# A change to a kernel

A Trainium2 kernel in Tile for eight cores. Each change is traced through the code before it is run; then its result is given, and at the end why.

## The inputs

From the reference program:

~~~python
kernel_name = 'mk_seq_preln_d1_jaxref_r8_4159b4'
~~~

The reference program's inputs, by name, type and shape, before any split over the cores:

~~~text
L0_attn_x: bfloat16 [8, 256, 256]
L0_attn_log_decay: bfloat16 [16]
L0_attn_Wq: bfloat16 [256, 256]
L0_attn_Wk: bfloat16 [256, 256]
L0_attn_Wv: bfloat16 [256, 256]
L0_attn_Wo: bfloat16 [256, 256]
L0_attn_Wg1: bfloat16 [256, 16]
L0_attn_Wg2: bfloat16 [16, 256]
L0_attn_norm_w: bfloat16 [256]
L0_ffn_router_w: bfloat16 [256, 8]
L0_ffn_gate_w: bfloat16 [8, 256, 512]
L0_ffn_up_w: bfloat16 [8, 256, 512]
L0_ffn_down_w: bfloat16 [8, 512, 256]
~~~

## The kernel

This version passes the check below.

~~~python
import concourse.bass as bass
from concourse import mybir
BF = mybir.dt.bfloat16
F32 = mybir.dt.float32
F16 = mybir.dt.float16
I32 = mybir.dt.int32
AF = mybir.ActivationFunctionType
ALU = mybir.AluOpType
AX = mybir.AxisListType
EPS = 1e-5
BIG = 16384.0
GROUP = [list(range(8))]
def input_shard_spec():
    return {"L0_attn_x": (("core_a", "core_b", "hbm"), None, None)}
def kernel(tc, ins, outs):
    nc = tc.nc
    V, S, G, T = nc.vector, nc.scalar, nc.gpsimd, nc.tensor
    out = outs[0]
    i = {k[3:]: v for k, v in ins.items()}
    with tc.sbuf_pool(name="sb", bufs=1) as sb, tc.psum_pool(name="ps", bufs=8) as pp, tc.manual_schedule():
        def st(shape, dt, name):
            return sb.tile(shape, dt, name=name)
        def pt(dt=F32):
            return pp.tile([128, 512 if dt == F32 else 1024], dt, name="ps", tag="ps")
        x = st([128, 2, 256], BF, "x")
        nc.sync.dma_start(out=x[:], in_=i["attn_x"][0].rearrange("(a p) d -> p a d", p=128))
        ldb = st([128, 16], BF, "ldb")
        nc.scalar.dma_start(out=ldb[:], in_=i["attn_log_decay"][:][None, :].broadcast_to([128, 16]))
        def wload(eng, name, cols):
            t = st([128, 2, cols], BF, "w_" + name)
            eng.dma_start(out=t[:], in_=i[name].rearrange("(k p) e -> p k e", p=128))
            return t
        wq = wload(nc.sync, "attn_Wq", 256)
        wk = wload(nc.sync, "attn_Wk", 256)
        wv = st([128, 2, 272], BF, "wv")
        nc.sync.dma_start(out=wv[:, :, 0:256], in_=i["attn_Wv"].rearrange("(k p) e -> p k e", p=128))
        nc.sync.dma_start(out=wv[:, :, 256:272], in_=i["attn_Wg1"].rearrange("(k p) e -> p k e", p=128))
        wg2 = st([48, 256], BF, "wg2")
        g1s = st([48, 256], BF, "g1s")
        G.memset(wg2[:], 0.0)
        G.memset(g1s[:], 0.0)
        for r in (0, 32):
            nc.sync.dma_start(out=wg2[r : r + 16, :], in_=i["attn_Wg2"][:, :])
        wo = wload(nc.sync, "attn_Wo", 256)
        rw = wload(nc.sync, "ffn_router_w", 8)
        nw16 = st([128, 2], BF, "nw16")
        nc.sync.dma_start(out=nw16[:], in_=i["attn_norm_w"].rearrange("(a p) -> p a", a=2))
        gw = st([128, 8, 2, 512], BF, "gw")
        uw = st([128, 8, 2, 512], BF, "uw")
        dw = st([128, 8, 4, 256], BF, "dw")
        for e in range(8):
            nc.sync.dma_start(out=gw[:, e], in_=i["ffn_gate_w"][e].rearrange("(k p) f -> p k f", p=128))
            nc.sync.dma_start(out=uw[:, e], in_=i["ffn_up_w"][e].rearrange("(k p) f -> p k f", p=128))
            nc.sync.dma_start(out=dw[:, e], in_=i["ffn_down_w"][e].rearrange("(k p) f -> p k f", p=128))
        small = dict(allow_small_or_imprecise_dtypes=True)
        onesb = st([128, 512], BF, "onesb")
        V.memset(onesb[:], 1.0)
        scr = st([128, 2], F32, "scr")
        V.memset(scr[:], 0.0)
        def table(func):
            S.activation(scr[:, 1:2], scr[:, 0:1], func)
        def warm(n, cols=512):
            p = pt()
            for _ in range(n):
                T.matmul(p[:, 0:cols], lhsT=onesb[:, 0:128], rhs=onesb[:, 0:cols], start=True, stop=True)
        table(AF.Exp)
        warm(3)
        onesf = st([128, 128], F32, "onesf")
        V.memset(onesf[:], 1.0)
        meanw = st([128, 128], BF, "meanw")
        V.memset(meanw[:], 1.0 / 256.0)
        blk = st([128, 8, 16], F32, "blk")
        V.memset(blk[:], 1.0)
        mhalf = st([128, 2], F32, "mhalf")
        V.memset(mhalf[:], -0.5)
        epst = st([128, 2], F32, "epst")
        V.memset(epst[:, 0:1], EPS)
        V.memset(epst[:, 1:2], EPS * 306.25)
        idb = st([128, 128], BF, "idb")
        G.affine_select(out=idb[:], in_=onesb[:, 0:128], pattern=[[-1, 128]], compare_op=ALU.is_equal, fill=0.0, base=0, channel_multiplier=1)
        dif = st([128, 32], F32, "dif")
        G.iota(dif[:], pattern=[[4, 32]], base=0, channel_multiplier=-1, **small)
        V.tensor_scalar(dif[:], dif[:], -3.0, None, ALU.max)
        c03 = st([128, 4], F32, "c03")
        G.iota(c03[:], pattern=[[1, 4]], base=0, channel_multiplier=0, **small)
        c41 = st([128, 32], F32, "c41")
        G.iota(c41[:], pattern=[[4, 32]], base=1, channel_multiplier=0, **small)
        for c, b in ((1, 0), (-1, 15)):
            G.affine_select(out=blk[:], in_=blk[:], pattern=[[-16 * c, 8], [0, 16]], compare_op=ALU.is_ge, fill=0.0, base=b, channel_multiplier=c)
        idf = st([128, 128], F32, "idf")
        ktz = st([128, 2, 8, 32], F32, "ktz")
        G.memset(ktz[:].rearrange("p a b c -> p (a b c)"), 0.0)
        G.affine_select(out=idf[:], in_=onesf[:], pattern=[[-1, 128]], compare_op=ALU.is_equal, fill=0.0, base=0, channel_multiplier=1)
        vz = st([128, 2, 2, 8, 32], F32, "vz")
        V.memset(vz[:].rearrange("p a b c d -> p (a b c d)"), 0.0)
        xt = st([128, 2, 256], BF, "xt")
        pxt = pt(BF)
        for k in range(2):
            for t in range(2):
                T.transpose(pxt[:, 256 * k + 128 * t : 256 * k + 128 * t + 128], x[:, t, 128 * k : 128 * k + 128], idb[:])
        S.copy(xt[:].rearrange("p a b -> p (a b)"), pxt[:, 0:512])
        def ln_var(srcs, nm):
            mv = st([128, 2, 2], F32, "mv" + nm)
            bs = [st([128, 6], F32, f"bs{nm}{t}") for t in range(2)]
            for t in range(2):
                V.bn_stats(bs[t][:], srcs[t])
            for t in range(2):
                V.bn_aggr(mv[:, t], bs[t][:])
            return mv
        mv1 = ln_var([x[:, 0], x[:, 1]], "1")
        rstd = st([128, 2], F32, "rstd")
        V.tensor_scalar(rstd[:], mv1[:, :, 1], EPS, None, ALU.add)
        ee = st([128, 648], F32, "ee")
        dpa = [ee[:, 0:256].rearrange("p (a b) -> p a b", a=8), ee[:, 320:576].rearrange("p (a b) -> p a b", a=8)]
        dqa = ee[:, 256:320].rearrange("p (a b) -> p a b", a=16)
        qa = ee[:, 576:640].rearrange("p (a b) -> p a b", a=2)
        qb = ee[:, 640:648].rearrange("p (a b) -> p a b", a=2)
        def outer(eng, dst, l, r):
            n, m = dst.shape[1], dst.shape[2]
            eng.tensor_tensor(dst, l.unsqueeze(2).broadcast_to([128, n, m]), r.unsqueeze(1).broadcast_to([128, n, m]), ALU.mult)
        ldm = st([128, 2, 8], F32, "ldm")
        ldc = st([128, 2], F32, "ldc")
        outer(G, dpa[0], ldb[:, 0:8], dif[:])
        G.tensor_tensor(ldm[:], ldb[:].rearrange("p (a b) -> p a b", a=2), blk[:, :, 0].unsqueeze(1).broadcast_to([128, 2, 8]), ALU.mult)
        outer(G, dqa, ldb[:], c03[:])
        G.tensor_tensor(rstd[:], rstd[:], mhalf[:], ALU.pow)
        S.activation(ee[:, 0:320], ee[:, 0:320], AF.Exp)
        outer(V, dpa[1], ldb[:, 8:16], dif[:])
        V.tensor_reduce(ldc[:], ldm[:], AX.X, ALU.add)
        outer(V, qa, ldc[:], c41[:])
        outer(V, qb, ldc[:], c03[:])
        S.activation(ee[:, 320:648], ee[:, 320:648], AF.Exp)
        warm(1)
        pmean = pt()
        for k in range(2):
            T.matmul(pmean[:, 0:256], lhsT=meanw[:], rhs=xt[:, k, :], start=(k == 0), stop=(k == 1))
        xc = st([128, 2, 256], F32, "xc")
        xhi = st([128, 2, 256], BF, "xhi")
        xlo = st([128, 2, 256], BF, "xlo")
        for k in range(2):
            V.tensor_tensor(xc[:, k], xt[:, k], pmean[:, 0:256], ALU.subtract)
            S.copy(xhi[:, k], xc[:, k])
        for k in range(2):
            V.tensor_tensor(xlo[:, k], xc[:, k], xhi[:, k], ALU.subtract)
        table(AF.Silu)
        warm(2)
        pR = pt()
        rb = st([128, 256], F32, "rb")
        for t in range(2):
            T.matmul(pR[:, 128 * t : 128 * t + 128], lhsT=rstd[:, t : t + 1].broadcast_to([128, 128]), rhs=idf[:], start=True, stop=True)
        V.tensor_copy(rb[:], pR[:, 0:256])
        par = st([128, 2], F32, "par")
        V.tensor_reduce(par[:, 0:1], blk[:, 0::2, 0:1].rearrange("p a b -> p (a b)"), AX.X, ALU.add)
        V.tensor_reduce(par[:, 1:2], blk[:, 1::2, 0:1].rearrange("p a b -> p (a b)"), AX.X, ALU.add)
        pq = [pt(), pt()]
        pk = [pt(), pt()]
        def proj_qk(h):
            n = 0
            for k in range(2):
                for xx in (xhi, xlo):
                    for dst, w in ((pq[h], wq), (pk[h], wk)):
                        T.matmul(dst[:, 0:256], lhsT=w[:, k, 128 * h : 128 * h + 128], rhs=xx[:, k, :], start=(n == 0), stop=(n == 3))
                    n += 1
        def proj_tok(dst, w, t):
            n = 0
            for k in range(2):
                for xx in (xhi, xlo):
                    T.matmul(dst, lhsT=xx[:, k, 128 * t : 128 * t + 128], rhs=w[:, k, :], start=(n == 0), stop=(n == 3))
                    n += 1
        proj_qk(0)
        proj_qk(1)
        qT = st([128, 2, 256], F32, "qT")
        ks = st([128, 2, 256], F32, "ks")
        kTm = [st([128, 2, 256], F32, f"kT{j}") for j in range(2)]
        def scale_qk(h):
            V.tensor_tensor(qT[:, h], pq[h][:, 0:256], rb[:], ALU.mult)
            V.tensor_tensor(ks[:, h], pk[h][:, 0:256], rb[:], ALU.mult)
        def silu_qk(h):
            S.activation(qT[:, h], qT[:, h], AF.Silu)
            for j in range(2):
                S.activation(kTm[j][:, h], ks[:, h], AF.Silu, scale=par[:, j : j + 1])
        dm = st([128, 16, 128], F32, "dm")
        def dm_mul(eng, g):
            eng.tensor_tensor(
                dm[:, 2 * g : 2 * g + 2].rearrange("p h (a b) -> p h a b", b=4),
                dpa[g // 4][:, 2 * (g % 4) : 2 * (g % 4) + 2].unsqueeze(3).broadcast_to([128, 2, 32, 4]),
                dqa[:, 2 * g : 2 * g + 2].unsqueeze(2).broadcast_to([128, 2, 32, 4]),
                ALU.mult,
            )
        def dm_sel(g):
            G.affine_select(out=dm[:, 2 * g : 2 * g + 2], in_=dm[:, 2 * g : 2 * g + 2], pattern=[[0, 2], [1, 128]], compare_op=ALU.is_ge, fill=0.0, base=0, channel_multiplier=-1)
        for g in range(4):
            dm_mul(G, g)
            dm_sel(g)
        scale_qk(0)
        silu_qk(0)
        scale_qk(1)
        silu_qk(1)
        for g in range(4, 8):
            dm_mul(V, g)
            dm_sel(g)
        pv = [pt(), pt()]
        proj_tok(pv[0][:, 0:272], wv, 0)
        scd = st([128, 16, 2, 128], F32, "scd")
        sc = {}
        def scores(h):
            sc[h] = [pt() for _ in range(4)]
            for j in range(2):
                for t in range(2):
                    for g in range(4):
                        T.matmul(
                            sc[h][g][:, 256 * j + 128 * t : 256 * j + 128 * t + 128],
                            lhsT=kTm[j][32 * g : 32 * g + 32, h, 128 * t : 128 * t + 128],
                            rhs=qT[32 * g : 32 * g + 32, h, 128 * t : 128 * t + 128],
                            start=True, stop=True, tile_position=(32 * g, 0),
                        )
        def decay(h, g, how):
            hd = 8 * h + 2 * g
            dmb = dm[:, hd : hd + 2].unsqueeze(2).broadcast_to([128, 2, 2, 128])
            s4 = sc[h][g][:].rearrange("p (j a b) -> p j a b", j=2, a=2)
            if how == "copy":
                S.copy(scd[:, hd : hd + 2], s4)
            elif how == "pool":
                G.tensor_tensor(scd[:, hd : hd + 2], scd[:, hd : hd + 2], dmb, ALU.mult)
            else:
                V.tensor_tensor(scd[:, hd : hd + 2], s4, dmb, ALU.mult)
        rx = st([128, 2, 272], BF, "rx")
        ro = st([128, 2, 264], F32, "ro")
        woT = st([128, 2, 256], BF, "woT")
        rcf = st([128, 2, 8], F32, "rcf")
        rm = st([128, 8], F32, "rm")
        blks = st([128, 8], F32, "blks")
        nwh = st([128, 2], F32, "nwh")
        og = st([128, 2, 256], F32, "og")
        sq = st([128, 2, 256], F32, "sq")
        on = st([128, 2, 256], F32, "on")
        rr = st([128, 2, 16], F32, "rr")
        rre = st([128, 2, 16, 16], F32, "rre")
        po = {}
        def o_T(h, *tt):
            if 0 in tt:
                po[h] = pt()
            for t in tt:
                if t == 1:
                    for g in range(4):
                        gs = slice(32 * g, 32 * g + 32)
                        T.matmul(po[h][gs, 128:256], lhsT=smk[gs, 32 * h : 32 * h + 32], rhs=qdT[gs, h], start=True, stop=False, tile_position=(32 * g, 32 * g), skip_group_check=True)
                for j in range(2):
                    for g in range(4):
                        T.matmul(
                            po[h][32 * g : 32 * g + 32, 128 * t : 128 * t + 128],
                            lhsT=vz[:, t, j, 4 * h + g, :],
                            rhs=scd[:, 8 * h + 2 * g + j, t],
                            start=(t == 0 and j == 0), stop=(j == 1), tile_position=(0, 32 * g), skip_group_check=True,
                        )
        def gate_o(h):
            V.scalar_tensor_tensor(og[:, h], th[:, 256 * h : 256 * h + 256], 1.0, po[h][:, 0:256], ALU.add, ALU.mult)
            S.activation(sq[:, h], og[:, h], AF.Square)
        def rms(h):
            pms = pt()
            for t in range(2):
                T.matmul(pms[:, 8 * t : 8 * t + 8], lhsT=sq[:, h, 128 * t : 128 * t + 128], rhs=blks[:], start=True, stop=True)
            V.tensor_scalar(rr[:, h], pms[:, 0:16], EPS, None, ALU.add)
            V.reciprocal(rr[:, h], rr[:, h])
            S.activation(rre[:, h], rr[:, h].unsqueeze(2).broadcast_to([128, 16, 16]), AF.Sqrt)
        def norm_o(h):
            prb = pt()
            for t in range(2):
                T.transpose(prb[:, 128 * t : 128 * t + 128], rre[:, h, 8 * t : 8 * t + 8].rearrange("p a b -> p (a b)"), idf[:])
            V.scalar_tensor_tensor(on[:, h], og[:, h], nwh[:, h : h + 1], prb[:, 0:256], ALU.mult, ALU.mult)
        def project(t, h):
            ts = slice(128 * t, 128 * t + 128)
            T.matmul(px[t][:, 0:264], lhsT=on[:, h, ts], rhs=ro[:, h, :], start=False, stop=(h == 1))
        scores(0)
        decay(0, 3, "copy")
        proj_tok(pv[1][:, 0:272], wv, 1)
        pkt = pt()
        proj_tok(pkt[:, 0:256], wk, 0)
        pr = pt()
        for k in range(2):
            T.matmul(pr[:, 0:8], lhsT=onesb[:, 0:128], rhs=rw[:, k, :], start=(k == 0), stop=(k == 1))
        decay(0, 0, "dve")
        g1 = st([128, 2, 16], F32, "g1")
        ktok = st([128, 16, 16], F32, "ktok")
        def silu_v(t):
            vv = pv[t][:, 0:256].rearrange("p (a j c) -> p j a c", a=8, j=2)
            for j in range(2):
                S.activation(vz[:, t, j, :, 16 * j : 16 * j + 16], vv[:, j], AF.Silu, scale=rstd[:, t : t + 1])
            S.activation(g1[:, t], pv[t][:, 256:272], AF.Copy, scale=rstd[:, t : t + 1])
        silu_v(0)
        S.activation(ktok[:], pkt[:, 0:256].rearrange("p (a b) -> p a b", a=16), AF.Silu, scale=rstd[:, 0:1])
        S.activation(rm[:], pr[:, 0:8], AF.Copy, scale=1.0 / 256.0)
        silu_v(1)
        decay(0, 1, "dve")
        decay(0, 2, "dve")
        decay(0, 3, "pool")
        scores(1)
        for j in range(2):
            V.tensor_tensor(ktz[:, j, :, 16 * j : 16 * j + 16], ktok[:, j::2, :], dm[:, j::2, 127:128].broadcast_to([128, 8, 16]), ALU.mult)
        qd = st([128, 2, 128], F32, "qd")
        G.tensor_tensor(
            qd[:].rearrange("p h (a b) -> p h a b", b=4), qa.unsqueeze(3).broadcast_to([128, 2, 32, 4]), qb.unsqueeze(2).broadcast_to([128, 2, 32, 4]), ALU.mult
        )
        pg1 = pt()
        for t in range(2):
            T.transpose(pg1[0:16, 128 * t : 128 * t + 128], g1[:, t], idf[:])
        S.copy(g1s[0:16], pg1[0:16, 0:256])
        decay(1, 3, "copy")
        decay(1, 0, "dve")
        V.tensor_tensor(g1s[32:48], pg1[0:16, 0:256], g1s[0:16], ALU.subtract)
        pkv = pt()
        for h in range(2):
            for g in range(4):
                for j in range(2):
                    T.matmul(
                        pkv[32 * g : 32 * g + 32, 32 * h : 32 * h + 32], lhsT=ktz[:, j, 4 * h + g, :], rhs=vz[:, 0, j, 4 * h + g, :],
                        start=(j == 0), stop=(j == 1), tile_position=(0, 32 * g), skip_group_check=True,
                    )
        smk = st([128, 64], F32, "smk")
        S.copy(smk[:], pkv[:, 0:64])
        o_T(0, 0)
        pg = pt()
        th = st([128, 512], F32, "th")
        for h in range(2):
            T.matmul(pg[:, 256 * h : 256 * h + 256], lhsT=wg2[:, 128 * h : 128 * h + 128], rhs=g1s[:], start=True, stop=True)
        S.activation(th[:], pg[:], AF.Tanh, scale=0.5)
        table(AF.Sqrt)
        qdT = st([128, 2, 128], F32, "qdT")
        V.tensor_tensor(qdT[:], qT[:, :, 128:256], qd[:], ALU.mult)
        decay(1, 3, "pool")
        decay(1, 1, "dve")
        decay(1, 2, "dve")
        G.memset(rx[:, 0, 128:256], 0.0)
        G.memset(rx[:, 1, 0:128], 0.0)
        G.tensor_copy(rx[:, 0, 0:128], idb[:])
        G.tensor_copy(rx[:, 1, 128:256], idb[:])
        G.tensor_tensor(rcf[:], rw[:], rm[:].unsqueeze(1).broadcast_to([128, 2, 8]), ALU.subtract)
        G.tensor_copy(rx[:, :, 256:264], rcf[:])
        G.tensor_tensor(rx[:, :, 264:272], rcf[:], rx[:, :, 256:264], ALU.subtract)
        G.tensor_copy(ro[:, :, 0:256], wo[:])
        o_T(0, 1)
        gate_o(0)
        pw = pt(BF)
        for e in range(2):
            for d in range(2):
                T.transpose(pw[:, 256 * e + 128 * d : 256 * e + 128 * d + 128], wo[:, d, 128 * e : 128 * e + 128], idb[:])
        o_T(1, 0, 1)
        S.copy(woT[:].rearrange("p a b -> p (a b)"), pw[:, 0:512])
        V.tensor_scalar(blks[:], blk[:, :, 0], 1.0 / 64.0, None, ALU.mult)
        V.tensor_scalar(nwh[:], nw16[:], 0.5, None, ALU.mult)
        gate_o(1)
        w8 = st([128, 8], F32, "w8")
        G.iota(w8[:], pattern=[[-1, 8]], base=8, channel_multiplier=0, **small)
        ut = st([128, 128], BF, "ut")
        G.affine_select(out=ut[:], in_=onesb[:, 0:128], pattern=[[1, 128]], compare_op=ALU.is_gt, fill=0.0, base=0, channel_multiplier=-1)
        eb = st([128, 8], BF, "eb")
        G.iota(eb[:], pattern=[[256, 8]], base=0, channel_multiplier=0, **small)
        G.affine_select(out=eb[:], in_=eb[:], pattern=[[0, 8]], compare_op=ALU.is_equal, fill=0.0, base=0, channel_multiplier=1)
        iov = st([128, 8, 64], F16, "iov")
        G.iota(iov[:], pattern=[[256, 8], [1, 64]], base=0, channel_multiplier=0, **small)
        thr = st([128, 8, 3], F32, "thr")
        G.iota(thr[:], pattern=[[0, 8], [64, 3]], base=64, channel_multiplier=0, **small)
        ovv = st([128, 8, 3], F32, "ovv")
        G.iota(ovv[:], pattern=[[256, 8], [64, 3]], base=64 - int(BIG), channel_multiplier=0, **small)
        ove = st([128, 8, 3], F32, "ove")
        G.iota(ove[:], pattern=[[1, 8], [0, 3]], base=0, channel_multiplier=0, **small)
        one24 = st([128, 24], F32, "one24")
        G.memset(one24[:], 1.0)
        rms(0)
        pwr = pt()
        for d in range(2):
            n = 0
            for e in range(2):
                for j in range(2):
                    T.matmul(pwr[:, 8 * d : 8 * d + 8], lhsT=woT[:, e, 128 * d : 128 * d + 128], rhs=rx[:, e, 256 + 8 * j : 264 + 8 * j], start=(n == 0), stop=(n == 3))
                    n += 1
        V.tensor_copy(ro[:, :, 256:264], pwr[:, 0:16].rearrange("p (d e) -> p d e", d=2))
        px = [pt(), pt()]
        for t in range(2):
            ts = slice(128 * t, 128 * t + 128)
            for k in range(2):
                T.matmul(px[t][:, 0:264], lhsT=xt[:, k, ts], rhs=rx[:, k, 0:264], start=(k == 0), stop=False)
                T.matmul(px[t][:, 256:264], lhsT=xt[:, k, ts], rhs=rx[:, k, 264:272], start=False, stop=(k == 1), skip_group_check=True)
        rms(1)
        norm_o(0)
        warm(4, 256)
        for t in range(2):
            project(t, 0)
        norm_o(1)
        warm(4, 256)
        for t in range(2):
            project(t, 1)
        mxz = st([128, 2], F32, "mxz")
        for t in range(2):
            V.tensor_reduce(mxz[:, t : t + 1], px[t][:, 256:264], AX.X, ALU.max)
        mv2 = ln_var([px[0][:, 0:256], px[1][:, 0:256]], "2")
        sd = st([128, 2], F32, "sd")
        sd17 = st([128, 2], F32, "sd17")
        S.activation(sd17[:], mv2[:, :, 1], AF.Sqrt, scale=306.25, bias=epst[:, 1:2])
        S.activation(sd[:], mv2[:, :, 1], AF.Sqrt, bias=epst[:, 0:1])
        table(AF.Silu)
        warm(7, 256)
        mc = st([128, 2], F32, "mc")
        V.tensor_tensor(mc[:], mxz[:], sd17[:], ALU.min)
        t8 = st([128, 2, 8], F32, "t8")
        wm = st([128, 2], F32, "wm")
        oh = st([128, 2, 8], BF, "oh")
        for t in range(2):
            V.scalar_tensor_tensor(t8[:, t], px[t][:, 256:264], mc[:, t : t + 1], w8[:], ALU.is_ge, ALU.mult)
        rstd2 = st([128, 2], F32, "rstd2")
        V.reciprocal(rstd2[:], sd[:])
        V.tensor_reduce(wm[:], t8[:], AX.X, ALU.max)
        nb2 = st([128, 2], F32, "nb2")
        V.scalar_tensor_tensor(nb2[:], mv2[:, :, 0], -1.0, rstd2[:], ALU.mult, ALU.mult)
        for t in range(2):
            V.tensor_scalar(oh[:, t], w8[:], wm[:, t : t + 1], None, ALU.is_equal)
        hb = st([128, 2, 256], BF, "hb")
        x1 = st([128, 2, 256], F32, "x1")
        for t in range(2):
            S.activation(hb[:, t], px[t][:, 0:256], AF.Identity, scale=rstd2[:, t : t + 1], bias=nb2[:, t : t + 1])
        pc = pt()
        for t in range(2):
            c = pc[:, 8 * t : 8 * t + 8]
            T.matmul(c, lhsT=onesb[:, 0:128], rhs=eb[:], start=True, stop=False)
            if t == 1:
                T.matmul(c, lhsT=onesb[:, 0:128], rhs=oh[:, 0], start=False, stop=False)
            T.matmul(c, lhsT=ut[:], rhs=oh[:, t], start=False, stop=True)
        for t in range(2):
            T.matmul(pc[:, 16:24], lhsT=onesb[:, 0:128], rhs=oh[:, t], start=(t == 0), stop=(t == 1))
        warm(4, 256)
        sl = st([128, 2], F32, "sl")
        tr = st([128, 2, 8], F32, "tr")
        for t in range(2):
            V.scalar_tensor_tensor(tr[:, t], pc[:, 8 * t : 8 * t + 8], 0.0, oh[:, t], ALU.add, ALU.mult, accum_out=sl[:, t : t + 1])
        pm = st([128, 2, 704], BF, "pm")
        for t in range(2):
            V.tensor_scalar(pm[:, t, 0:512], iov[:].rearrange("p a b -> p (a b)"), sl[:, t : t + 1], None, ALU.is_equal)
        fl = st([128, 24], F32, "fl")
        V.tensor_tensor(fl[:].rearrange("p (e r) -> p e r", r=3), pc[:, 16:24].unsqueeze(2).broadcast_to([128, 8, 3]), thr[:], ALU.is_gt)
        xs = st([128, 2, 704], BF, "xs")
        def dispatch(c0, c1):
            w = c1 - c0
            p = pt()
            for d in range(2):
                for t in range(2):
                    T.matmul(p[:, 256 * d : 256 * d + w], lhsT=hb[:, t, 128 * d : 128 * d + 128], rhs=pm[:, t, c0:c1], start=(t == 0), stop=(t == 1))
            S.copy(xs[:, 0, c0:c1], p[:, 0:w])
            V.tensor_copy(xs[:, 1, c0:c1], p[:, 256 : 256 + w])
        pmT = st([128, 7, 256], BF, "pmT")
        page = [(128 * k, 128) for k in range(4)] + [(512 + 64 * c, 64) for c in range(3)]
        def transposes(ks):
            p = pt(BF)
            for q, k in enumerate(ks):
                s0, w = page[k]
                for t in range(2):
                    T.transpose(p[0:w, 256 * q + 128 * t : 256 * q + 128 * t + 128], pm[:, t, s0 : s0 + w], idb[:])
            w = page[ks[0]][1]
            V.tensor_copy(pmT[0:w, ks[0] : ks[-1] + 1].rearrange("p a b -> p (a b)"), p[0:w, 0 : 256 * len(ks)])
        ob = st([128, 3], F32, "ob")
        oe = st([128, 3], F32, "oe")
        oei = st([128, 4], I32, "oei")
        t24 = st([128, 6, 24], F32, "t24")
        rk = st([128, 24], F32, "rk")
        gk = st([128, 24], F32, "gk")
        so = st([128, 2, 3], F32, "so")
        def find(c):
            V.scalar_tensor_tensor(t24[:, 3 + c], gk[:], float(c + 1), ove[:].rearrange("p e r -> p (e r)"), ALU.is_equal, ALU.mult, accum_out=oe[:, c : c + 1])
            V.scalar_tensor_tensor(t24[:, c], gk[:], float(c + 1), ovv[:].rearrange("p e r -> p (e r)"), ALU.is_equal, ALU.mult, accum_out=ob[:, c : c + 1])
        def place(c):
            for t in range(2):
                V.tensor_scalar(so[:, t, c : c + 1], ob[:, c : c + 1], -1.0, sl[:, t : t + 1], ALU.mult, ALU.add)
            V.tensor_scalar(so[:, :, c], so[:, :, c], -BIG, None, ALU.add)
            for t in range(2):
                V.tensor_scalar(pm[:, t, 512 + 64 * c : 576 + 64 * c], iov[:, 0, :], so[:, t, c : c + 1], None, ALU.is_equal)
        dispatch(0, 256)
        V.tensor_tensor_scan(rk[:], one24[:], fl[:], 0.0, ALU.mult, ALU.add)
        dispatch(256, 512)
        V.tensor_tensor(gk[:], rk[:], fl[:], ALU.mult)
        find(0)
        V.tensor_copy(oei[:, 0:1], oe[:, 0:1])
        transposes([0, 1, 2, 3])
        place(0)
        er = nc.sync.value_load(oei[0:1, 0:1], min_val=0, max_val=7)
        gwo = st([128, 2, 512], BF, "gwo")
        uwo = st([128, 2, 512], BF, "uwo")
        dwo = st([128, 4, 256], BF, "dwo")
        for dst, w in ((gwo, gw), (uwo, uw), (dwo, dw)):
            nc.sync.dma_start(out=dst[:].rearrange("p a b -> p (a b)"), in_=w[:, bass.ds(er, 1)].rearrange("p e a b -> p (e a b)"))
        ys = st([128, 7, 256], BF, "ys")
        def wsel(w, wo_, e):
            return w[:, e] if isinstance(e, int) else wo_[:] if e is None else w[:, bass.ds(e, 1)].rearrange("p e a b -> p (e a) b")
        def gate_up(k, experts):
            pgt = pt()
            pup = pt()
            for dst, w, wo_ in ((pgt, gw, gwo), (pup, uw, uwo)):
                for j, e in enumerate(experts):
                    for m in range(4):
                        for kk in range(2):
                            T.matmul(dst[:, 256 * j + 64 * m : 256 * j + 64 * m + 64], lhsT=wsel(w, wo_, e)[:, kk, 128 * m : 128 * m + 128], rhs=xs[:, kk, page[k][0] + 64 * j : page[k][0] + 64 * j + 64], start=(kk == 0), stop=(kk == 1))
            return pgt, pup
        def act_gate(pgu, n):
            sg = sb.tile([128, 512], BF, name="sg", tag="sg", bufs=3)
            S.activation(sg[:, 0:n], pgu[0][:, 0:n], AF.Silu)
            return sg
        def mul_up(pgu, sg, n):
            hh = sb.tile([128, 512], BF, name="hh", tag="hh", bufs=3)
            V.tensor_tensor(hh[:, 0:n], pgu[1][:, 0:n], sg[:, 0:n], ALU.mult)
            return hh
        def down(k, experts, hh):
            py = pt()
            for m in range(4):
                for j, e in enumerate(experts):
                    T.matmul(py[64 * j : 64 * j + 64, 0:256], lhsT=hh[:, 256 * j + 64 * m : 256 * j + 64 * m + 64], rhs=wsel(dw, dwo, e)[:, m, :], start=(m == 0), stop=(m == 3), tile_position=(0, 64 * j), skip_group_check=True)
            w = 64 * len(experts)
            S.copy(ys[0:w, k], py[0:w, 0:256])
        chunks = [[2 * k, 2 * k + 1] for k in range(4)] + [[None]]
        gu, sg, hh = {}, {}, {}
        def up(k):
            gu[k] = gate_up(k, chunks[k])
            sg[k] = act_gate(gu[k], 256 * len(chunks[k]))
        def mul(k):
            hh[k] = mul_up(gu[k], sg[k], 256 * len(chunks[k]))
        pf = []
        def combine(k):
            w = page[k][1]
            if not pf:
                pf.extend([pt(), pt()])
            for t in range(2):
                T.matmul(pf[t][:, 0:256], lhsT=pmT[0:w, k, 128 * t : 128 * t + 128], rhs=ys[0:w, k], start=(k == 0), stop=(k == 4))
        pb = st([128, 2], F32, "pb")
        up(0)
        up(1)
        for t in range(2):
            S.copy(x1[:, t], px[t][:, 0:256])
        mul(0)
        dispatch(512, 576)
        transposes([4])
        down(0, chunks[0], hh[0])
        up(2)
        mul(1)
        V.tensor_tensor(pb[:], mc[:], rstd2[:], ALU.mult)
        down(1, chunks[1], hh[1])
        S.activation(pb[:], pb[:], AF.Tanh, scale=0.5)
        up(3)
        mul(2)
        V.tensor_scalar(pb[:], pb[:], 0.5, 0.5, ALU.mult, ALU.add)
        down(2, chunks[2], hh[2])
        up(4)
        mul(3)
        combine(0)
        combine(1)
        down(3, chunks[3], hh[3])
        mul(4)
        combine(2)
        down(4, chunks[4], hh[4])
        combine(3)
        combine(4)
        ob_t = [st([128, 256], BF, f"ob_t{t}") for t in range(2)]
        every = [st([128, 8, 256], BF, f"every{t}") for t in range(2)]
        for t in range(2):
            V.scalar_tensor_tensor(ob_t[t][:], pf[t][:, 0:256], pb[:, t : t + 1], x1[:, t], ALU.mult, ALU.add)
        with tc.collective(replica_groups=GROUP, shared_outs=[every[0][:], every[1][:]], sems=2) as cc:
            recv = cc.sems
            for t in range(2):
                cc.remote_dma_broadcast_einops(every[t][:], ob_t[t][:], remote_sem=recv[t], repeat="R p f -> S p R f")
            for t in range(2):
                cc.wait_inc(recv[t], 16, acquire=[every[t][:]])
                (nc.sync if t == 0 else nc.scalar).dma_start(out=out.rearrange("r (a p) d -> p a r d", p=128)[:, t], in_=every[t][:])
~~~

## The check

Each version is built for the chip and then run in the instruction-level simulator with its race detector on. The run must end, and the outputs must be finite and agree with the reference within bounds. A version can fail by a data race, a semaphore race, a deadlock, NaN or inf, wrong values, a read of memory that it has not written, or a refusal by the build. The simulator fills memory that was never written with NaN and refuses most reads of bytes that still belong to an earlier tile. Tile gives a tile its slot at its first write; tiles of one tag take their slots in the order in which the code first writes them, while other ready work may be reordered; a deadlock over slots is found when the kernel is built.

## Change 1, to the kernel above

~~~diff
--- before.py
+++ after.py
@@ -20,7 +20,11 @@
     with tc.sbuf_pool(name="sb", bufs=1) as sb, tc.psum_pool(name="ps", bufs=8) as pp, tc.manual_schedule():
         def st(shape, dt, name):
             return sb.tile(shape, dt, name=name)
+        reuse = {F32: [], BF: []}
         def pt(dt=F32):
+            if reuse[dt]:
+                reuse[dt].append(reuse[dt].pop(0))
+                return reuse[dt][-1]
             return pp.tile([128, 512 if dt == F32 else 1024], dt, name="ps", tag="ps")
         x = st([128, 2, 256], BF, "x")
         nc.sync.dma_start(out=x[:], in_=i["attn_x"][0].rearrange("(a p) d -> p a d", p=128))
@@ -478,6 +482,7 @@
         V.tensor_tensor(gk[:], rk[:], fl[:], ALU.mult)
         find(0)
         V.tensor_copy(oei[:, 0:1], oe[:, 0:1])
+        V.tensor_copy(oei[:, 3:4], rk[:, 23:24])
         transposes([0, 1, 2, 3])
         place(0)
         er = nc.sync.value_load(oei[0:1, 0:1], min_val=0, max_val=7)
@@ -555,6 +560,25 @@
         down(4, chunks[4], hh[4])
         combine(3)
         combine(4)
+        many = nc.values_load(oei[0:1, 3:4], engines=(mybir.EngineType.PE, mybir.EngineType.Activation, mybir.EngineType.DVE), min_val=0, max_val=3)
+        with tc.If(many > 1):
+            reuse[F32], reuse[BF] = [pt() for _ in range(4)], [pt(BF)]
+            for c in (1, 2):
+                find(c)
+                V.tensor_copy(oei[:, c : c + 1], oe[:, c : c + 1])
+                place(c)
+            for c in (1, 2):
+                dispatch(512 + 64 * c, 576 + 64 * c)
+                transposes([4 + c])
+                e1 = nc.tensor.value_load(oei[0:1, c : c + 1], min_val=0, max_val=7)
+                p2 = gate_up(4 + c, [e1])
+                h2 = mul_up(p2, act_gate(p2, 256), 256)
+                down(4 + c, [e1], h2)
+            for t in range(2):
+                p = pt()
+                for c in (1, 2):
+                    T.matmul(p[:, 0:256], lhsT=pmT[0:64, 4 + c, 128 * t : 128 * t + 128], rhs=ys[0:64, 4 + c], start=(c == 1), stop=(c == 2))
+                V.scalar_tensor_tensor(x1[:, t], p[:, 0:256], pb[:, t : t + 1], x1[:, t], ALU.mult, ALU.add)
         ob_t = [st([128, 256], BF, f"ob_t{t}") for t in range(2)]
         every = [st([128, 8, 256], BF, f"every{t}") for t in range(2)]
         for t in range(2):
~~~

### Trace

1. Diff, in order.
 - Hunk 1: `reuse = {F32: [], BF: []}`. `pt` rotates through a non-empty list, else makes a tile of tag "ps" (8 slots).
 - Hunk 2: `V.tensor_copy(oei[:, 3:4], rk[:, 23:24])`, F32 to I32, one new column of `oei`.
 - Hunk 3: `many` is loaded on PE, Activation and DVE. `tc.If(many > 1)` takes five PSUM tiles, then runs find/place/dispatch/transposes/gate_up/down for c = 1, 2, and adds the sum into `x1`. Indices touched: `oe`, `ob`, `so` columns 1, 2; `pm`/`xs` columns 576:704; `pmT`/`ys` pages 5, 6; tags "sg" and "hh".

2. Hunk 1 outside the If. Both lists are empty until the If, so every earlier `pt()` returns a fresh tile as before. In `reuse[F32], reuse[BF] = [pt() for _ in range(4)], [pt(BF)]` the right side is evaluated first, while the lists are empty: five distinct tiles, here R0..R3 and B0. After the If the text calls `pt` no more, so no tile leaks out of the block.

3. Do five PSUM slots exist there? Still to be read later are `pf[0]` and `pf[1]`, used by `ob_t`. `px` had its last read at `S.copy(x1[:, t], px[t][:, 0:256])`, and `pc` its last at `tr`/`fl`. `py` of `down(4)` ends with its copy to `ys`, before `combine(4)`. So 2 are held, 5 wanted, 7 of 8. Could slots be handed out strictly in rotation? From `pf[0]` at position p: `pf[1]` p+1, py of `down(3)` p+2, py of `down(4)` p+3, then the five at p+4..p+8, and p+8 would be `pf[0]`'s own slot, still to be read after the block. The passing code rules rotation out: `px` outlives `rms(1)`, two `norm_o`, several `warm`, `pc`, two dispatches, transposes and two `up` calls, well over eight tiles. Slots come from the free ones, so no cycle.

4. The rotation by hand. c=1: dispatch takes R0, transposes B0, `pgt` R1, `pup` R2, `py` R3. c=2: R0, B0, R1, R2, R3 again. Final loop: t=0 R0, t=1 R1. Is an old reader overtaken? R0 of c=1 is read by `S.copy` and `V.tensor_copy` into `xs`; the c=2 matmul writing R0 is a write after read on one tile, which the tile access history tracks, so semaphores hold it back. R1 goes from Silu's read to the next `pgt`, R2 from the multiply's read, R3 from the copy into `ys`. The same tracking also keeps TensorE off a bank that ScalarE or VectorE is reading. Each group begins with `start=True`; the Trainium skill's PSUM page says that clears the written bits of the bank's quadrants, not data. In `dispatch`, d=0 completes its group before d=1 starts, and in `gate_up` each m completes before the next, so no open partial sum is cleared.

5. Indices. `page` holds (512,64), (576,64), (640,64) at 4, 5, 6. c=1: dispatch(576, 640), w=64, writes R0 columns 0:64 and 256:320. c=2: dispatch(640, 704), ending exactly at the 704 of `pm` and `xs`. `transposes([6])` writes `p[0:64, 0:256]` and `pmT[0:64, 6:7]`, inside 7. `t24[:, 3 + c]` reaches 5 of 6; `so[:, t, 2]` is the last of 3. `down` writes `ys[0:64, 5]` and then `[0:64, 6]`. All inside.

6. Who writes before each first read? `pm` 576:640 by `place(1)`, 640:704 by `place(2)`, both before the dispatches. `xs` of the page by dispatch, all 128 partitions, both d. `pmT` rows 0:64 by transposes, and only `pmT[0:64, ...]` is read. `ys[0:64, 5..6]` by down. `x1` by the S.copy pair, `pb` by its third operation after `up(3)`. `oei[:, 3]` is written after the scan fills `rk`. If the block is skipped, nothing after it reads anything written only inside; `x1` stays as the earlier copies left it.

7. Register operands. `e1` is loaded on `nc.tensor` from `oei[0:1, c : c + 1]`, after VectorE's copy in the same block, a tracked read after write. Its users are matmul operands only, on the same engine. `wsel` gives `w[:, bass.ds(e, 1)]` as [128, 2, 512] for gate and up, [128, 4, 256] for `dw`; `[:, kk, 128*m...]` and `[:, m, :]` fit. Dimension 0 stays the partition.

8. Which engines work inside the If? find and place: VectorE. dispatch: TensorE, ScalarE, VectorE. transposes: TensorE, VectorE. gate_up: TensorE; act_gate: ScalarE; mul_up: VectorE; down: TensorE, ScalarE; final add: VectorE. These are exactly the three loaded with `many`; no GpSimd, no DMA. All five added PSUM tiles are therefore reached only by engines that may touch PSUM.

9. Is the bound max 3 true? `fl` flags counts above 64, 128, 192 for each expert. With 256 tokens, one expert with all gives 3; 65+65+65+61 gives 3. No split of 256 gives 4. `rk[:, 23]` is the running sum's end, whole in F32, same on all partitions since `pc[:, 16:24]` is an all-ones product.

10. Values, for many = 2. `find(1)` matches gk = 2, giving the second overflow page. `find(2)` matches none: ob = 0, oe = 0, so `so` = sl − 16384, negative, never equal to `iov[:, 0, :]` in 0..63. Then `pm` is 0, `xs` 0, Silu(0)·0 = 0, and page 6 adds 0. For a match, ob = 256e + 64(r+1) − 16384 and so = sl − 256e − 64(r+1), the slot in the page. The final add is p·pb + x1, then `ob_t` = pf·pb + x1: each overflow token is scaled once by `pb`, as on the main path. With many ≤ 1 the result is unchanged.

11. Final operand legality: `scalar_tensor_tensor` takes one PSUM tensor, an SBUF scalar and `x1` in place with equal pattern; all start at partition 0. "sg" and "hh" have three slots each, whose earlier tiles were consumed by mul and down.

12. Weighing. No fault was followed to an end. The riskiest access is the first write of the fifth PSUM tile while `pf` is held; it closes on the count 2 + 5 ≤ 8 with `bufs=8`. What remains is how the builder treats a branch held by three engines, which the printed lines do not show failing. A pass is expected.

Verdict before the run: it passes the check (chance of passing: 85 in 100).

### Result

The version passed the check.

## Why change 1 passed

A near version deadlocked:

~~~text
concourse.bass_interp.DeadlockException: Deadlock detected!
Tile ps_956 (needed by I-939, BassTileConditionalBlock from kernel.py::560) is waiting for a slot of tag 'ps' (without tag= or offset=, a tile's tag is its name) of pool 'ps' (bufs=8); only 2 of that tag's slots are held (by ps_897, ps_898), but this control-flow block can't start until as many are free as its body uses.
If the tiles on a line above must be live at the same time, raise bufs= for their tag or give some of them another tag.
Core 0, ins I-1064, InstTensorScalarPtr from kernel.py::580 deadlocked waiting for instruction I-1055, InstTensorScalarPtr from kernel.py::576 to complete in instruction I-1064
[cut]
~~~

From that version to this one:

~~~diff
--- before.py
+++ after.py
@@ -21,5 +21,9 @@
         def st(shape, dt, name):
             return sb.tile(shape, dt, name=name)
+        reuse = {F32: [], BF: []}
         def pt(dt=F32):
+            if reuse[dt]:
+                reuse[dt].append(reuse[dt].pop(0))
+                return reuse[dt][-1]
             return pp.tile([128, 512 if dt == F32 else 1024], dt, name="ps", tag="ps")
         x = st([128, 2, 256], BF, "x")
@@ -559,4 +563,5 @@
         many = nc.values_load(oei[0:1, 3:4], engines=(mybir.EngineType.PE, mybir.EngineType.Activation, mybir.EngineType.DVE), min_val=0, max_val=3)
         with tc.If(many > 1):
+            reuse[F32], reuse[BF] = [pt() for _ in range(4)], [pt(BF)]
             for c in (1, 2):
                 find(c)
~~~

The place where it could most easily have broken is PSUM slots of tag "ps" at the `tc.If`. The rule comes from the near version's message: "this control-flow block can't start until as many are free as its body uses".

Without `reuse`, each `pt()` in the body makes a new tile. Each c takes `dispatch` 1, `transposes` 1, `gate_up` 2 and `down` 1, so 5; two trips make 10, and the closing `p = pt()` for t = 0, 1 makes 12. Two of the 8 slots are held by ps_897 and ps_898, likely `pf[0]` and `pf[1]`, which `ob_t` reads after the block. Six stay free, so the block, which is I-939 and needs ps_956, never starts. The wait of I-1064 on I-1055 is likely `ob_t` waiting for the block's write to `x1`.

Here `reuse[F32], reuse[BF] = [pt() for _ in range(4)], [pt(BF)]` makes five tiles while both lists are empty, and `pt` then rotates them. The body uses 5, and 2 + 5 = 7 of 8. Reuse is safe because a rewrite of a rotated tile waits for its earlier readers through Tile's access tracking. The near version's deadlock is found at build, so nothing of it reaches a chip.

The trace in hindsight. The forecast was right. Step 3 decided it: `pf` holds 2 slots, the block takes 5, 8 exist. Step 2 supports it, since the lists fill before rotation starts, and step 4's order R0, B0, R1, R2, R3 recounts correctly.

Step 3 treated five tiles as wanted together, but did not state the message's rule that the whole body's use must be free before the block starts; the count is the same under it. Its claim that slots come from the free ones was inferred from the long-lived `px`.

The result settles step 12's open doubt about a branch held by three engines building. Whether the drawn inputs enter the branch is not printed, so the values of steps 9 and 10 may not have been exercised.

To carry over. When work moves into a Tile conditional block while tiles that its body does not use hold slots of a tag, as `pf` does here, count every tile of that tag that the body allocates, not only those live together, and add the slots held across the block before comparing with `bufs`. Where tiles are rotated by hand to cut that count, check that each rewrite follows the earlier readers of the same tile.
